# A change to a kernel

A Trainium2 kernel in raw Bass. Each change is traced through the code before it is run; then its result is given, and at the end why.

## The inputs

The reference program's inputs, by name, type and shape:

~~~text
x: float32 [4, 512, 512]
ctx_2048: float32 [4, 1601, 512]
L0_attn_Wi: float32 [512, 512]
L0_attn_Wf: float32 [512, 512]
L0_attn_Wg: float32 [512, 512]
L0_attn_Wo: float32 [512, 512]
L0_attn_gnorm_w: float32 [512]
L0_xattn_Wq: float32 [512, 512]
L0_xattn_Wk: float32 [512, 512]
L0_xattn_Wv: float32 [512, 512]
L0_ffn_w_ln1: float32 [512]
L0_ffn_wq: float32 [512, 512]
L0_ffn_bq: float32 [512]
L0_ffn_wk: float32 [512, 512]
L0_ffn_bk: float32 [512]
L0_ffn_wv: float32 [512, 512]
L0_ffn_bv: float32 [512]
L0_ffn_wo: float32 [512, 512]
L0_ffn_w_ln2: float32 [512]
L0_ffn_w_router: float32 [512, 8]
L0_ffn_w_gate_e: float32 [8, 512, 352]
L0_ffn_w_up_e: float32 [8, 512, 352]
L0_ffn_w_down_e: float32 [8, 352, 512]
L0_ffn_w_sh_gate: float32 [512, 1408]
L0_ffn_w_sh_up: float32 [512, 1408]
L0_ffn_w_sh_down: float32 [1408, 512]
L0_ffn_w_sh_eg: float32 [512, 1]
~~~

## The kernel

This version passes the check below. Parts that the changes do not touch are left out, as marked.

~~~python
import math
from contextlib import ExitStack
import numpy as np
import concourse.bass as bass
from concourse import mybir
F32 = mybir.dt.float32
F32R = mybir.dt.float32r
BF16 = mybir.dt.bfloat16
ALU = mybir.AluOpType
ACT = mybir.ActivationFunctionType
AX_X = mybir.AxisListType.X
P = 128
B, T, H = 4, 512, 512
KC = H // P
TT = T // P
N = 512
XH, XD = 32, 16
CTX = 1601
CT = -(-CTX // P)
LAST = CTX - (CT - 1) * P
HH = XH // 2
HG = 4
NG = HH // HG
SPLIT_ROWS = 6 * XD
SH, SD = 16, 32
NEXP, MI, SI = 8, 352, 1408
IT = [(0, 128), (128, 128), (256, 96)]
CHUNKS = (2, 1, 2, 2, 2, 2)
SW = max(CHUNKS) * P
assert sum(CHUNKS) * P == SI
UNIT_BUFS = 4
class Count:
    def __init__(self, eng, sem, base=0):
        self.eng, self.sem, self.base, self.n = eng, sem, base, 0
    def done(self, ins):
        ins.then_inc(self.sem, 1)
        self.n += 1
    def wait(self):
        self.eng.wait_ge(self.sem, self.base + self.n)
def apart(eng, sem, value, s_apart):
    eng.wait_ge(sem, value)
    eng.sem_inc(s_apart, 1)
def one(ap):
    return ap.rearrange("p o n -> p (o n)")
PASSED = []
class Memory:
    def __init__(self, nc, stack, tag=""):
        self.nc, self.stack, self.tag, self.sems = nc, stack, tag, []
        stack.callback(self.clear)
    def sb(self, name, shape, dt=F32):
        return self.stack.enter_context(self.nc.sbuf_tensor(self.tag + name, shape, dt))
    def banks(self):
        psum = self.stack.enter_context(self.nc.psum_tensor(self.tag + "psum", [P, 8, N], F32))
        return psum, [psum[:, i, :] for i in range(8)]
    def sem(self, *names):
        got = [self.nc.alloc_semaphore(self.tag + n) for n in names]
        self.sems += got
        return got if len(got) > 1 else got[0]
    def clear(self):
        PASSED.extend(self.sems)
    def clear_passed(self):
        if PASSED:
            self.nc.clear_and_free_semaphores(list(PASSED))
            PASSED.clear()
class Region:
    def __init__(self, nc, m, name, columns):
        self.nc, self.name, self.columns = nc, name, columns
        self.offset = -(-nc.sbuf_base // 32) * 32
        m.sb(name, [P, columns])
    def tile(self, name, at, *shape, dt=F32):
        assert at % 8 == 0 and at + math.prod(shape) <= self.columns
        return self.nc.alloc_sbuf_tensor_at(f"{self.name}_{name}", [P, *shape], dt, offset=self.offset + 4 * at)[:]
def identities(nc, ident, ident16):
    with ExitStack() as stack:
        s_id = Memory(nc, stack).sem("identity")
        block = stack.enter_context(nc.Block())
        @block.gpsimd
        def _(pool):
            for i, t in enumerate((ident, ident16)):
                pool.memset(t[:], 0.0).then_inc(s_id, 1)
                pool.wait_ge(s_id, 2 * i + 1)
                pool.affine_select(out=t[:], in_=t[:], compare_op=ALU.not_equal, fill=1.0, base=0,
                                   pattern=[[-1, P]], channel_multiplier=1).then_inc(s_id, 1)
def product3(pe, out, lhs_hi, lhs_lo, rhs_hi, rhs_lo, chunks, first=True, last=True):
    terms = [(a, b) for c in range(chunks) for a, b in ((lhs_hi, rhs_hi), (lhs_hi, rhs_lo), (lhs_lo, rhs_hi))]
    for i, (a, b) in enumerate(terms):
        c = i // 3
        mm = pe.matmul(out, a(c), b(c), start=first and i == 0, stop=last and i == len(terms) - 1)
    return mm
def keep_busy(pe, dst, ident, times):
    for _ in range(times):
        pe.transpose(dst[:, 0:P], ident[:], ident[:])
def batches(eng, batch):
    with eng.Fori(0, B - 1) as b:
        batch(b, False)
# ... lines 96 to 101 stand in the diff
        self.wq_hi, self.wq_lo = (E.tile(f"c_wq{i}", i * U, KC, H, dt=F32R) for i in range(2))
        self.w_hi, self.w_lo = (E.tile(f"c_w{i}", (2 + 2 * i) * U, KC, 2 * H, dt=F32R) for i in range(2))
        self.c_hi, self.c_lo = (E.tile(f"c_c{i}", 6 * U + i * 2 * KC * P, 2, KC, P, dt=F32R) for i in range(2))
        self.raw = E.tile("c_unit", 14 * U, UNIT_BUFS, H)
        self.c_raw = E.tile("c_raw", 15 * U, self.LOADED, KC, P)
        self.ms, self.rr = (E.tile(f"c_roots{i}", 16 * U + i * UNIT_BUFS * XH, UNIT_BUFS, XH) for i in range(2))
class LayerNorm:
    STEPS = 3 * TT
    def __init__(self, dve, X, row, tiles, own, s_ve, s_rstd, s_apart, b):
        self.dve, self.X, self.row, self.own, self.b = dve, X, row, own, b
        self.stats, self.mv, self.ve, self.rstd = tiles
        self.s_ve, self.s_rstd, self.s_apart = s_ve, s_rstd, s_apart
    def tile(self, t):
        return one(self.X[:, bass.ds(self.row(t), 1), :])
    def statistics(self, t):
        self.own.done(self.dve.bn_stats(self.stats[:, t, :], self.tile(t)))
    def variances(self):
        apart(self.dve, self.own.sem, self.own.base + self.own.n, self.s_apart)
        for t in range(TT):
            self.own.done(self.dve.bn_aggr(self.mv[:, t, :], self.stats[:, t, :]))
        self.own.wait()
        self.dve.tensor_scalar(self.ve[:], self.mv[:, :, 1], 1e-5, None, ALU.add).then_inc(self.s_ve, 1)
    def scale(self, s_each=None, ts=range(TT)):
        self.dve.wait_ge(self.s_rstd, self.b + 1)
        for t in ts:
            xt = self.tile(t)
            ins = self.dve.tensor_scalar(xt, xt, self.mv[:, t, 0:1], self.rstd[:, t:t + 1], ALU.subtract, ALU.mult)
            if s_each is None:
# ... lines 130 to 132 left out
        if s_each is None:
# ... lines 134 to 139 left out
def hgrn(nc, X, ident, d):
    with ExitStack() as stack:
        m = Memory(nc, stack, "r_")
        U = KC * H
        E = Region(nc, m, "E", 16 * U + 2 * UNIT_BUFS * XH)
        w_hi = [E.tile(f"w_hi{i}", at * U, KC, H, dt=F32R) for i, at in enumerate((0, 2, 4, 10))]
        w_lo = [E.tile(f"w_lo{i}", at * U, KC, H, dt=F32R) for i, at in enumerate((1, 3, 5, 11))]
        x_hi, x_lo = (E.tile(f"x{i}", at * U, 2, KC, T, dt=F32R) for i, at in enumerate((6, 8)))
        w_raw = [E.tile("w_raw0", 14 * U, KC, H), m.sb("w_raw1", [P, KC, H])]
        x_raw = E.tile("x_raw", 15 * U, KC, T)
        o_hi, o_lo = (E.tile(f"o{i}", at * U, KC, T, dt=F32R) for i, at in enumerate((12, 13)))
        ahead = CrossStart(E)
        gw = m.sb("gw", [P, KC])
        sq = m.sb("sq", [P, H])
        red = m.sb("red", [P, XH])
        sig = m.sb("sig", [P, 2, 4, T])
        v = m.sb("v", [P, T])
        o = m.sb("o", [P, 2, T])
        sg = m.sb("sg", [P, T])
        og = m.sb("og", [P, 2, T])
        osq = m.sb("osq", [P, T])
        sumsq = m.sb("sumsq", [P, 2, T])
        ones = m.sb("ones", [P, 1])
        half = m.sb("half", [P, XH])
        ms = m.sb("ms", [P, TT])
        rr = m.sb("rr", [P, TT])
        stats = m.sb("stats", [P, TT, 6])
        mv = m.sb("mv", [P, TT, 2])
        ve = m.sb("ve", [P, TT])
        rstd = m.sb("rstd", [P, TT])
# ... lines 170 to 176 stand in the diff
        s_piece = m.sem(*[f"piece{i}" for i in range(2 * KC)])
        s_wo, s_xhi0, s_xlo0 = m.sem("wo", "xhi0", "xlo0")
        s_whi, s_wlo, s_x, s_xhi, s_xlo = m.sem("whi", "wlo", "x", "xhi", "xlo")
        s_gate, s_sig, s_v, s_free, s_o = m.sem("gate", "sig", "v", "free", "o")
        s_og, s_ohi, s_olo, s_acc = m.sem("og", "ohi", "olo", "acc")
        s_y, s_ss, s_z, s_ms, s_r, s_ve, s_rstd = m.sem("y", "ss", "z", "ms", "r", "ve", "rstd")
        s_dve, s_pool, s_norm = m.sem("dve", "pool", "norm")
        s_wq, s_wqhi, s_wqlo, s_kv, s_kvhi, s_kvlo = m.sem("wq", "wqhi", "wqlo", "kv", "kvhi", "kvlo")
        s_c, s_chi, s_clo = m.sem(*[f"c{i}" for i in range(CrossStart.LOADED)]), m.sem("chi"), m.sem("clo")
        s_xt, s_xthi, s_xtlo, s_q, s_qraw, s_qms, s_qr = m.sem("xt", "xthi", "xtlo", "q", "qraw", "qms", "qr")
        m.clear_passed()
        block = stack.enter_context(nc.Block())
        order = ["L0_attn_Wi", "L0_attn_Wf", "L0_attn_Wg"]
        PIECES = [(0, 0), (0, 1), (1, 0), (1, 1), (2, 0), (2, 1), (0, 2), (1, 2), (2, 2), (0, 3), (1, 3), (2, 3)]
        split_before = lambda i, t: PIECES.index((i, t)) + 1
        raw_piece = lambda i, t: w_raw[i % 2][:, t, :].rearrange("p (k n) -> p k n", k=KC)
        GATES = 3 * KC
        place = lambda n, g: 2 * g + n if n < 2 else 3 * n + g
        def load_piece(eng, i, t):
            eng.dma_start(w_raw[i % 2][:, t, :], d[order[i]][t]).then_inc(s_piece[i % 2 * KC + t], 16)
        @block.sync
        def _(sp):
# ... lines 199 to 224 left out
            for n in range(ahead.LOADED):
                sp.dma_start(ahead.c_raw[:, n], d["ctxT"][0, n].rearrange("p (k t) -> p k t", k=KC)).then_inc(s_c[n], 16)
            for n in range(ahead.SPLIT, ahead.LOADED):
                sp.wait_ge(s_c[n], 16)
        @block.gpsimd
        def _(pool):
# ... lines 231 to 262 left out
            for i in range(ahead.ROOTS):
                pool.wait_ge(s_qms, i + 1)
                pool.tensor_tensor(ahead.rr[:, i], ahead.ms[:, i], half[:], ALU.pow).then_inc(s_qr, 1)
        @block.scalar
        def _(act):
            def split_piece(i, t):
                act.wait_ge(s_piece[i % 2 * KC + t], 32 if i == 2 else 16)
                act.activation(w_hi[i][:, :, t * P:(t + 1) * P], raw_piece(i, t), ACT.Copy).then_inc(s_whi, 1)
            def split_w(i):
                act.wait_ge(s_wo, 16)
                act.activation(w_hi[i][:], w_raw[i % 2][:], ACT.Copy).then_inc(s_whi, 1)
# ... lines 274 to 288 left out
            def sigmoids(n, js):
                for j in js:
                    g, s = ((0, 1.0), (1, 1.0), (1, -1.0), (2, 1.0))[j]
                    act.wait_ge(s_gate, place(n, g) + 1)
                    if n >= 2:
                        act.wait_ge(s_free, n - 1)
                    act.activation(sig[:, n % 2, j, :], gate_bank(n, g), ACT.Sigmoid, scale=s).then_inc(s_sig, 1)
            def high_queries(j):
# ... lines 297 to 299 left out
                act.activation(ahead.wq_hi[:, ks], w_raw[0][:, ks], ACT.Copy).then_inc(s_wqhi, 1)
            for n in range(B * KC):
# ... lines 302 to 321 left out
                if n == B * KC - 1:
                    act.wait_ge(s_kv, 16)
                    act.wait_ge(s_gate, GATES * B)
                    act.activation(ahead.w_hi[:, :, 0:H], w_raw[1][:], ACT.Copy).then_inc(s_kvhi, 1)
# ... lines 326 to 332 left out
            for i in range(TT):
                act.wait_ge(s_q, i + 1)
                act.activation(ahead.raw[:, i], query_bank[i], ACT.Copy).then_inc(s_qraw, 1)
                if i == 1:
                    for n in range(ahead.SPLIT):
                        act.wait_ge(s_c[n], 16)
                        act.wait_ge(s_gate, GATES * B)
                        act.activation(ahead.c_hi[:, n], ahead.c_raw[:, n], ACT.Copy).then_inc(s_chi, 1)
        @block.vector
        def _(dve):
            dve.memset(ones[:], 1.0).then_inc(s_const, 1)
            own = Count(dve, s_dve)
            def split_piece(i, t):
                ts = slice(t * P, (t + 1) * P)
                dve.wait_ge(s_whi, split_before(i, t))
                dve.tensor_tensor(w_lo[i][:, :, ts], raw_piece(i, t), w_hi[i][:, :, ts], ALU.subtract).then_inc(s_wlo, 1)
# ... lines 349 to 354 left out
            def split_w(i):
                dve.wait_ge(s_whi, len(PIECES) + 1)
                dve.tensor_tensor(w_lo[i][:], w_raw[i % 2][:], w_hi[i][:], ALU.subtract).then_inc(s_wlo, 1)
# ... lines 358 to 360 left out
            def low_queries(j):
                ks = slice(j * KC // 2, (j + 1) * KC // 2)
                dve.wait_ge(s_wqhi, j + 1)
                dve.tensor_tensor(ahead.wq_lo[:, ks], w_raw[0][:, ks], ahead.wq_hi[:, ks], ALU.subtract).then_inc(s_wqlo, 1)
            def gated(n):
                q, t = n % 2, n % KC
                dve.wait_ge(s_sig, n * 4 + 1)
                dve.tensor_tensor(v[:], gate_bank(n, 0), sig[:, q, 0, :], ALU.mult).then_inc(s_v, 1)
                dve.wait_ge(s_v, n + 1)
                dve.wait_ge(s_sig, n * 4 + 3)
# ... lines 371 to 377 left out
                dve.wait_ge(s_sig, n * 4 + 4)
                dve.tensor_tensor(sg[:], gate_bank(n, 2), sig[:, q, 3, :], ALU.mult).then_inc(s_free, 1)
                dve.wait_ge(s_o, n + 1)
                dve.wait_ge(s_free, n + 1)
# ... lines 382 to 389 left out
            def mean_square(i):
                dve.wait_ge(s_qraw, i + 1)
                own.done(dve.tensor_tensor(sq[:], ahead.raw[:, i], ahead.raw[:, i], ALU.mult))
# ... lines 393 to 395 left out
                dve.tensor_scalar(ahead.ms[:, i], red[:], 1.0 / XD, 1e-6, ALU.mult, ALU.add).then_inc(s_qms, 1)
            def low_weights(ks):
                dve.wait_ge(s_kvhi, 1)
                for k in ks:
                    dve.tensor_tensor(ahead.w_lo[:, k, 0:H], w_raw[1][:, k], ahead.w_hi[:, k, 0:H], ALU.subtract).then_inc(s_kvlo, 1)
            def low_context(n):
                dve.wait_ge(s_chi, n + 1)
                dve.tensor_tensor(ahead.c_lo[:, n], ahead.c_raw[:, n], ahead.c_hi[:, n], ALU.subtract).then_inc(s_clo, 1)
            def residual(b):
# ... lines 405 to 412 left out
                for t in range(TT):
                    dve.wait_ge(s_y, b * TT + t + 1)
                    dve.scalar_tensor_tensor(X[:, b * TT + t], y_bank[t % 2], rr[:, t:t + 1], X[:, b * TT + t], ALU.mult, ALU.add).then_inc(s_z, 1)
# ... lines 416 to 457 left out
        def _(pe):
            pe.wait_ge(s_const, 2)
            keep_busy(pe, ss_bank, ident, 44)
            def gate(n, g):
# ... lines 462 to 464 left out
                if old >= 0:
# ... lines 466 to 468 left out
                    elif og_ == 1:
                        pe.wait_ge(s_sig, 4 * on + 3)
                    else:
                        pe.wait_ge(s_free, on + 1)
# ... lines 473 to 476 left out
                for c in range(KC):
                    if n == 0 and g == 0:
                        pe.wait_ge(s_xlo0, c + 1)
                    mm = product3(pe, gate_bank(n, g), lambda _: w_hi[g][:, c, ts], lambda _: w_lo[g][:, c, ts],
                                  lambda _: x_hi[:, (b + 1) % 2, c, :], lambda _: x_lo[:, (b + 1) % 2, c, :], 1, first=c == 0, last=c == KC - 1)
                mm.then_inc(s_gate, 1)
            def project(b):
# ... lines 484 to 488 left out
                for t in range(TT):
                    last = pe.matmul(ss_bank[:, t:t + 1], sumsq[:, 1, t * P:(t + 1) * P], ones[:], start=t == 0, stop=True, skip_group_check=True)
                last.then_inc(s_ss, 1)
                pe.wait_ge(s_olo, b * KC + KC)
                pe.wait_ge(s_wlo, len(PIECES) + 1)
                for t in range(TT):
                    ts = slice(t * P, (t + 1) * P)
                    if b * TT + t >= 2:
                        pe.wait_ge(s_z, b * TT + t - 1)
                    product3(pe, y_bank[t % 2], lambda c: o_hi[:, c, ts], lambda c: o_lo[:, c, ts],
                             lambda c: w_hi[3][:, c, :], lambda c: w_lo[3][:, c, :], KC).then_inc(s_y, 1)
                    if b == 2:
                        turn(t)
            def turn(i):
                pe.wait_ge(s_norm, LayerNorm.STEPS)
                pe.wait_ge(s_ms, 3)
                if i:
                    pe.wait_ge(s_xtlo, i)
                for c in range(KC):
                    mm = pe.transpose(ss_bank[:, c * P:(c + 1) * P], X[:, i, c * P:(c + 1) * P], ident[:])
                mm.then_inc(s_xt, 1)
            def query(i):
                ts = slice(i * P, (i + 1) * P)
                pe.wait_ge(s_xtlo, i + 1)
                pe.wait_ge(s_wqlo, 2)
                if i < 2:
                    pe.wait_ge(s_sig, 4 * (B * KC - 1) - 1)
# ... lines 516 to 522 stand in the diff
                for n in range(2):
                    gate(n, g)
            for n in range(2, B * KC):
                for g in range(3):
                    gate(n, g)
                if n and n % KC == 0:
                    project(n // KC - 1)
            query(0)
            query(1)
# ... lines 532 to 539 stand in the diff
        self.kind, self.i, self.index, self.nth = kind, i, index, nth
        self.normalise = []
class Timeline:
    QT, KU = TT, -(-CT // 2)
    UPB = QT + 2 * KU
    JPB = QT + 2 * CT
    TILES = B * (XH // HG) * CT
    UNITS = 2 * TILES
    NQ = XH // HG
    FIRST = (0, 4, 8, CT)
    SECOND = (0, 4, CT)
    BEHIND = (CT - 1, CT - 1)
    EARLY = CT + 2
    QUARTERS = 4
    def __init__(self):
        self.items, self.nths, self.of = [], {"X": TT}, {}
        for key in self.first_half():
            self.put(*key)
        self.prologue = list(self.items)
        at = {p.index: p for p in self.items}
        for p in self.items:
            if p.kind == "T":
# ... lines 562 to 575 left out
    def first_half(self):
        q, kv, t = (lambda i: ("Q", i)), (lambda i: ("KV", i)), (lambda i: ("T", i))
# ... lines 578 to 584 left out
    def kind_of(self, job):
# ... lines 586 to 588 left out
        return "KV", b * 2 * CT + j - TT
# ... lines 590 to 602 left out
    def softmax(self):
        blocks = -(-self.UNITS // 3)
        sums, apart_, fill, done_at = [], [], [], {}
        heavy = [(h, *key) for h in range(1, 2 * B) for key in
                 ([("Q", h // 2 * TT + j) for j in range(TT)] if h % 2 == 0 else []) + [("KV", h * CT + lt) for lt in range(CT)]]
# ... lines 608 to 675 left out
        assert not heavy and not turns and not xs and not later
        self.ahead = put_at["T", B * self.UPB - 1] + 2
        for h in range(1, 2 * B):
            last = put_at["T", self.unit_of("KV", h * CT + CT - 1)]
            assert last <= edge(h) - 4, (h, last, edge(h))
        keys_at = lambda q: put_at["T", self.unit_of("KV", q // 4 * CT + CT - 1)]
        load_at = {q: max(done_at[q - 2] + 1, keys_at(q) if q % 4 == 0 else 0) for q in range(2, B * self.NQ)}
        return sums, apart_, fill, load_at
def cross_attention(nc, X, regions, first, begun, ident, d):
# ... lines 685 to 689 left out
    CB, PB, RB, VB = 4, 3, 4, 6
# ... lines 691 to 698 left out
    with ExitStack() as stack:
        m = Memory(nc, stack, "c_")
        R, S, A, Q = regions
        sw_hi, sw_lo, h_hi, h_lo, qk_hi, qk_lo = first
        N = Region(nc, m, "N", 2 * UNIT_BUFS * XH)
        assert (begun.offset, begun.offset + 64 * KC * H) == (R.offset, N.offset)
        w_hi, w_lo, wq_hi, wq_lo = begun.w_hi, begun.w_lo, begun.wq_hi, begun.wq_lo
# ... lines 706 to 712 left out
        c_raw, raw = begun.c_raw, begun.raw
        assert (CB, RB) == (begun.LOADED, UNIT_BUFS)
# ... lines 715 to 721 left out
        c_hi, c_lo = begun.c_hi, begun.c_lo
        sq = m.sb("sq", [P, H])
        red = m.sb("red", [P, XH])
        ms, rr = begun.ms, begun.rr
# ... lines 726 to 741 left out
        psum, bank = m.banks()
        score_banks = [psum[:, 2 * i:2 * i + 2, :] for i in range(3)]
        o_bank = bank[6]
        bank_of = lambda piece: bank[(piece.index - len(line.prologue)) % 8] if piece.index < len(line.prologue) else bank[7]
        s_apart = m.sem("apart")
        s_const, s_w, s_whi, s_wlo, s_warm = m.sem("const", "w", "whi", "wlo", "warm")
        s_c, s_chi, s_clo = m.sem(*[f"c{i}" for i in range(CB)]), m.sem("chi"), m.sem("clo")
# ... lines 749 to 760 left out
        block = stack.enter_context(nc.Block())
        last_products = line.of["KV", 2 * B * CT - 1]
        last_turn = line.of["T", B * line.UPB - 1]
        LOADS = 16 * (HG + HG // 2 + 1)
        def load_ctx(eng, n):
            eng.wait_ge(s_clo, n - CB + 1)
            eng.dma_start(c_raw[:, n % CB], d["ctxT"][n // CT // 2, n % CT].rearrange("p (k t) -> p k t", k=KC)).then_inc(s_c[n % CB], 16)
        @block.sync
        def _(sp):
            def store_keys(piece):
                _, h, first, tiles = line.parts(piece.i)
# ... lines 772 to 774 left out
                for r, part in enumerate((t_hi, t_lo)):
                    sp.dma_start(kd[h // 2, c:c + 2, :, r, first * P:(first + tiles) * P].rearrange("c p n -> p c n"),
                                 part[:, u % 2, :, 0:tiles * P].bitcast(F32)).then_inc(s_kst[u % 2], 16)
# ... lines 778 to 782 left out
            def store_queries(b, c):
                sp.wait_ge(s_t, line.of["T", b * line.UPB + TT - 1].nth)
                for a, part in enumerate((q_hi, q_lo)):
                    sp.dma_start(qd[b, c, :, :, a, :], part[:, c].bitcast(F32).unsqueeze(1).to_broadcast([P, 2, T])).then_inc(s_qst[c], 16)
            def store(piece):
                if piece.kind == "T" and line.parts(piece.i)[0] == "K":
                    store_keys(piece)
                if piece.kind == "KV":
# ... lines 791 to 800 left out
            def load_quad(q, first, last, s_done):
# ... lines 802 to 805 left out
                if first == 0:
# ... lines 807 to 809 left out
                for i in range(VB + 1):
                    tiles = [n for n in range(h * CT + last) if v_buf(n) == i]
                    if tiles:
                        sp.wait_ge(s_vst[i], 16 * len(tiles))
                sp.dma_start(vq[:, buf, first:last].rearrange("p l h e -> p l (h e)"), vd[b, :, first:last, g * HG * VW:(g + 1) * HG * VW]).then_inc(s_done, 16)
                for i in range(2):
                    units = [u for u in range(h * KU + -(-last // 2)) if u % 2 == i]
                    sp.wait_ge(s_kst[i], 32 * len(units))
                for i, x in pairs:
                    rows = kd[b, c, x * XD:(x + 2) * XD, :, first * P:last * P].rearrange("p r n -> (p r) n")
                    for a in range(2):
                        sp.dma_start(kq[a:P:2, buf, i, first * P:last * P].bitcast(F32), rows).then_inc(s_done, 16)
            sp.dma_start(w_raw[:], d["WkvT"][:, H:2 * H].rearrange("(k p) n -> p k n", p=P)).then_inc(s_w, 16)
            pieces = [(line.FIRST[i], line.FIRST[i + 1]) for i in range(3)]
            def first_quads(piece):
                for i, (a, z) in enumerate(pieces):
                    if (piece.kind, piece.i) == ("T", line.unit_of("KV", z - 1)):
# ... lines 827 to 829 left out
                for i, tile in enumerate(line.BEHIND):
                    if (piece.kind, piece.i) == ("T", line.unit_of("KV", tile)):
# ... lines 832 to 835 left out
            for k in range(BLOCKS):
# ... lines 837 to 844 left out
                if k == line.ahead:
# ... lines 846 to 854 left out
                if k == line.ahead + 10:
# ... lines 856 to 859 left out
        def _(pool):
# ... lines 861 to 865 left out
            def split(job):
# ... lines 867 to 869 left out
                pool.tensor_copy(c_hi[:, job % 2], c_raw[:, n % CB]).then_inc(s_chi, 1)
                pool.wait_ge(s_chi, n + 1)
                pool.tensor_tensor(c_lo[:, job % 2], c_raw[:, n % CB], c_hi[:, job % 2], ALU.subtract).then_inc(s_clo, 1)
# ... lines 873 to 881 left out
            pool.sem_inc(s_r, begun.ROOTS)
            for piece in line.items:
                if piece.kind in ("Q", "KV"):
                    if line.ends(piece.kind, piece.i) and piece.index >= begun.ROOTS:
                        root(line.unit_of(piece.kind, piece.i))
                    job = line.job_of(piece.kind, piece.i) + 2
                    if job < B * line.JPB and line.kind_of(job)[0] == "KV" and line.kind_of(job)[1] >= line.EARLY:
                        split(job)
                if piece is line.fill[7]:
# ... lines 891 to 893 left out
                if piece is last_turn:
# ... lines 895 to 917 left out
        def _(act):
            def high_part(n):
                job = line.job_of("KV", n)
# ... lines 921 to 923 left out
                act.activation(c_hi[:, job % 2], c_raw[:, n % CB], ACT.Copy).then_inc(s_chi, 1)
            act.wait_ge(s_const, 1)
            act.activation(first_exp[:], half[:, 0:1], ACT.Exp).then_inc(s_warm, 1)
            act.sem_inc(s_chi, begun.SPLIT)
            for n in range(line.EARLY):
                if n == 4:
                    act.wait_ge(s_w, 16)
                    act.activation(w_hi[:, :, H:2 * H], w_raw[:], ACT.Copy).then_inc(s_whi, 1)
# ... lines 932 to 934 left out
                piece = line.of["KV", n]
                unit, src = line.unit_of("KV", n), bank_of(piece)
# ... lines 937 to 950 left out
        def _(dve):
# ... lines 952 to 969 left out
            def split_low(n):
                job = line.job_of("KV", n)
                dve.wait_ge(s_chi, n + 1)
                dve.tensor_tensor(c_lo[:, job % 2], c_raw[:, n % CB], c_hi[:, job % 2], ALU.subtract).then_inc(s_clo, 1)
            def low_weights(i):
                ks = slice(i * KC // 2, (i + 1) * KC // 2)
                dve.wait_ge(s_whi, 1)
                dve.tensor_tensor(w_lo[:, ks, H:2 * H], w_raw[:, ks], w_hi[:, ks, H:2 * H], ALU.subtract).then_inc(s_wlo, 1)
            def take(piece, early, units):
                i, src = piece.i, bank_of(piece)
                if piece.kind != "KV" or not early:
                    dve.wait_ge(s_put, piece.index + 1)
                if piece.kind == "X":
# ... lines 983 to 986 left out
                    own.done(dve.tensor_copy(c_hi[:, job % 2], chunks))
                    own.wait()
                    dve.tensor_tensor(c_lo[:, job % 2], chunks, c_hi[:, job % 2], ALU.subtract).then_inc(s_x, 1)
# ... lines 990 to 994 left out
                if piece.kind == "KV" and not early:
                    unit = line.unit_of("KV", i)
# ... lines 997 to 1003 left out
                if piece.kind == "KV" and early and 2 <= i < line.EARLY - 2:
# ... lines 1005 to 1055 left out
                if piece.kind in ("Q", "KV") and line.ends(piece.kind, i) and piece.index >= begun.MEANS and (piece.kind, i) != ("KV", CT - 1):
                    if piece.kind == "KV":
                        dve.wait_ge(s_k, i + 1)
                    mean_square(line.unit_of(piece.kind, i))
                if piece.kind == "Q" and early and i == TT - 1:
                    split_low(TT - 2)
                    normalise(begun.ROOTS)
# ... lines 1063 to 1082 left out
            dve.sem_inc(s_ms, begun.MEANS)
            dve.sem_inc(s_clo, begun.SPLIT)
            dve.sem_inc(s_wlo, 1)
            dve.wait_ge(s_const, 4)
            for piece in line.prologue:
                take(piece, True, piece.normalise)
                if piece.kind == "KV" and piece.i in (5, 6):
                    low_weights(piece.i - 5)
                if (piece.kind, piece.i) == ("T", line.unit_of("KV", 7)):
                    dve.wait_ge(s_k, CT)
                    mean_square(line.unit_of("KV", CT - 1))
            norm, normed = None, 0
            for k in range(BLOCKS + 3):
# ... lines 1096 to 1122 left out
                self_attention_ahead(k - line.ahead)
        @block.tensor
        def _(pe):
            def emptied(piece):
                if piece.kind == "KV":
# ... lines 1128 to 1133 left out
                        pe.wait_ge(s_qb, piece.nth // line.QUARTERS)
                else:
                    pe.wait_ge({"X": s_x, "Q": s_q, "T": s_t, "O": s_o}[piece.kind], piece.nth)
            def put(piece):
                i, dst = piece.i, bank_of(piece)
                if piece.index >= len(line.prologue):
                    emptied(line.items[piece.index - 1])
                elif piece.index >= 8:
                    emptied(line.items[piece.index - 8])
                if piece.kind == "X":
                    if i >= (B - 1) * TT:
                        pe.wait_ge(s_norm, LayerNorm.STEPS)
                    for c in range(KC):
                        mm = pe.transpose(dst[:, c * P:(c + 1) * P], X[:, i, c * P:(c + 1) * P], ident[:])
                if piece.kind in ("Q", "KV"):
                    buf = line.job_of(piece.kind, i) % 2
                    lhs = (lambda c: c_hi[:, buf, c, :], lambda c: c_lo[:, buf, c, :])
                    if piece.kind == "Q":
                        pe.wait_ge(s_x, i + 1)
                        rhs = (lambda c: wq_hi[:, c, :], lambda c: wq_lo[:, c, :])
                    else:
                        s = i // CT % 2
# ... lines 1156 to 1162 stand in the diff
                    if what[0] == "Q":
                        for c in range(KC):
                            mm = pe.transpose(dst[:, c * P:(c + 1) * P], raw[:, i % RB, c * P:(c + 1) * P], ident[:])
                    else:
                        for x in range(what[3]):
                            for c in range(2):
                                at = (c * what[3] + x) * P
                                mm = pe.transpose(dst[:, at:at + P], raw[:, i % RB, x * HD + c * P:x * HD + (c + 1) * P], ident[:])
                if piece.kind == "H":
                    pe.wait_ge(s_xs, TT)
                    for t in range(TT):
                        mm = pe.transpose(dst[:, t * P:(t + 1) * P], xs[:, t, i * P:(i + 1) * P], ident[:])
                if piece.kind == "A":
                    nth, part = divmod(i, line.QUARTERS)
                    step, i = divmod(nth, 2)
                    fs = slice(step * P, (step + 1) * P)
                    pe.wait_ge(s_slo, i + 1)
                    pe.wait_ge(s_hlo, KC)
                    mm = product3(pe, dst[:], lambda _: sw_hi[i][:, part, fs], lambda _: sw_lo[i][:, part, fs],
                                  lambda _: h_hi[:, part, :], lambda _: h_lo[:, part, :], 1, first=part == 0, last=part == KC - 1)
                if piece.kind == "O":
                    pe.wait_ge(s_oc, i + 1)
                    for t in range(TT):
                        mm = pe.transpose(dst[:, t * P:(t + 1) * P], oT[:, t * P:(t + 1) * P], ident[:])
# ... lines 1187 to 1228 left out
            keep_busy(pe, bank[0], ident, 10)
WR, LG = 72, 16
def first_step(regions):
    R, S, _, Q = regions
    w_hi = [R.tile(f"s_hi{i}", 2 * i * KC * H, KC, H, dt=F32R) for i in range(3)]
    w_lo = [R.tile(f"s_lo{i}", (2 * i + 1) * KC * H, KC, H, dt=F32R) for i in range(3)]
    h_hi, h_lo = (S.tile(f"s_h{i}", i * KC * T, KC, T, dt=F32R) for i in range(2))
    qk_hi, qk_lo = (Q.tile(f"s_qk{i}", i * 4 * T, 2, 2, T, dt=F32R) for i in range(2))
    return w_hi, w_lo, h_hi, h_lo, qk_hi, qk_lo
def experts_input(regions):
    R, _, A, _ = regions
# ... lines 1240 to 1249 left out
class Item:
    def __init__(self, kind, n, i, index, nth, bank, old):
        self.kind, self.n, self.i, self.index, self.nth, self.bank, self.old = kind, n, i, index, nth, bank, old
HEADS_AT_ONCE = P // SD
# ... lines 1254 to 1260 left out
class Steps:
    N = B * KC
    def __init__(self):
# ... lines 1264 to 1267 left out
        for n in range(self.N):
# ... lines 1269 to 1271 left out
            for r in range(NR):
# ... lines 1273 to 1278 left out
                if r < 2 and n + 2 < self.N:
# ... lines 1280 to 1284 left out
                if n == self.N - 2 and r == 2:
                    product("G", 1, 0)
                if n == self.N - 1:
# ... lines 1288 to 1302 left out
            if n + 1 < self.N:
                self.turn.append(self.item("T", n + 1, 0))
        self.ahead = [self.item("G", B - 2, k) for k in range(KC)]
        self.last = [self.item("O", B - 1, t) for t in range(TT)]
# ... lines 1307 to 1312 left out
    def item(self, kind, n, i):
        nth = self.counts[kind] = self.counts.get(kind, 0) + 1
        if kind == "G" and n >= B - 2:
            bank = i
        elif kind == "R" and n == B - 1:
            bank = HEADS_AT_ONCE
        else:
            bank = 6 + self.spare % 2
            self.spare += 1
        self.items.append(Item(kind, n, i, len(self.items), nth, bank, self.user.get(bank)))
        self.user[bank] = self.items[-1]
# ... lines 1324 to 1326 left out
def self_attention(nc, X, regions, first, ahead, hx, slots, ident, ident16, d):
# ... lines 1328 to 1331 left out
    STEPS = line.N
    widths = (T, T, T - ROUNDS[2][0] * P)
    with ExitStack() as stack:
        m = Memory(nc, stack, "s_")
        R, S, A, Q = regions
        w_hi, w_lo, h_hi, h_lo, qk_hi, qk_lo = first
        U = Region(nc, m, "U", 8 * KC * MI)
        up_hi, up_lo = (U.tile(f"s_up{i}", i * 4 * KC * MI, 2, 2, KC, MI, dt=F32R) for i in range(2))
        AREA, FULL = 2 * KC * MI, KC * H
        areas = U.tile("s_areas", 0, 4, AREA)
        w_hi, w_lo = w_hi + [U.tile("s_w_hi3", AREA, KC, H, dt=F32R)], w_lo + [U.tile("s_w_lo3", 3 * AREA, KC, H, dt=F32R)]
        x_in = [R.tile(f"s_in{i}", i * KC * H, TT, H) for i in (4, 5)]
        (g_hi, g_lo), (up_raw, wr, wr_hi, wr_lo, logit, w2) = ahead
# ... lines 1345 to 1368 left out
        psum, bank = m.banks()
        s_apart = m.sem("apart")
        s_bank, o_bank, sum_bank = bank[0:HPC], bank[4], bank[5]
        bank_of = lambda item: bank[item.bank]
# ... lines 1373 to 1381 left out
        s_in, s_ahead, s_wrhi, s_wr = m.sem("in0", "in1"), m.sem("ahead"), m.sem("wrhi"), m.sem("wr")
# ... lines 1383 to 1388 left out
        block = stack.enter_context(nc.Block())
        @block.sync
        def _(sp):
            sp.dma_start(wo_raw, d["wo"].rearrange("(k p) n -> p k n", p=P)).then_inc(s_w, 16)
            for dst, src in ((bqk[:], d["bqk"]), (sin, d["sin"].rearrange("p (a n) -> p a n", a=2)), (cos, d["cos"]), (w1[:], d["w1"]), (bv[:], d["bv"])):
                sp.dma_start(dst, src).then_inc(s_ld, 16)
# ... lines 1395 to 1465 left out
        def _(act):
# ... lines 1467 to 1527 left out
            act.activation(w_hi[3], wo_raw, ACT.Copy).then_inc(s_whi, 1)
# ... lines 1529 to 1531 left out
            for n in range(STEPS):
# ... lines 1533 to 1536 left out
                for r in range(NR):
                    act.wait_ge(s_st, n * NR + r + 1)
                    act.wait_ge(s_pv, n * NR + r)
                    act.activation(pT[:, 0, :, 0:widths[r]], psum[:, 0:HPC, 0:widths[r]], ACT.Exp, scale=SCALE).then_inc(s_ex, 1)
# ... lines 1541 to 1560 left out
            for t in range(TT):
# ... lines 1562 to 1564 left out
                take(line.ahead[t])
# ... lines 1566 to 1575 left out
        def _(dve):
# ... lines 1577 to 1587 left out
            def take(item):
# ... lines 1589 to 1600 left out
                if item.kind == "O":
# ... lines 1602 to 1609 left out
                    if item.n == B - 1:
                        dve.wait_ge(s_put, line.ahead[-1].index + 1)
# ... lines 1612 to 1628 left out
            def maximum(n, r):
# ... lines 1630 to 1634 left out
                for at, t in zip((0, BESIDE), MAXIMA[r]):
                    dve.reduce_max(topx[:, t // 2, t % 2, ::SD], psum[:, 0:HPC, at:at + (t + 1) * P], AX_X).then_inc(s_top, 1)
# ... lines 1637 to 1647 left out
            dve.tensor_tensor(w_lo[3], wo_raw, w_hi[3], ALU.subtract).then_inc(s_wlo, 1)
# ... lines 1649 to 1714 left out
            for item in line.last[0:1] + line.ahead[0:2] + line.last[1:2] + line.ahead[2:4] + line.last[2:3]:
# ... lines 1716 to 1720 left out
            take(line.last[3])
# ... lines 1722 to 1730 left out
        def _(pe):
            rows = [slice(SD * j, SD * j + SD) for j in range(HPC)]
            def put(item, part=None):
                dst = bank_of(item)
                if item.old and part != 1:
# ... lines 1736 to 1739 left out
                k0, chunks = {None: (0, KC), 0: (0, KC - 1), 1: (KC - 1, 1)}[part]
                ends = {"first": part != 1, "last": part != 0}
                h = (lambda k: h_hi[:, k0 + k, :], lambda k: h_lo[:, k0 + k, :])
                if item.kind == "H":
                    pe.wait_ge(s_xs, line.root("H", n) * TT + TT)
                    for t in range(TT):
                        mm = pe.transpose(dst[:, t * P:(t + 1) * P], xs[:, t, i * P:(i + 1) * P], ident[:])
                if item.kind == "A":
# ... lines 1748 to 1750 left out
                    mm = product3(pe, dst, lambda k: w_hi[i][:, k0 + k, fs], lambda k: w_lo[i][:, k0 + k, fs], *h, chunks, **ends)
                if item.kind == "V":
                    if n:
                        pe.wait_ge(s_hlo, n * KC)
                    mm = product3(pe, dst, lambda k: h_hi[:, k0 + k, ts], lambda k: h_lo[:, k0 + k, ts],
                                  lambda k: w_hi[2][:, k0 + k, :], lambda k: w_lo[2][:, k0 + k, :], chunks, **ends)
                if item.kind == "O":
                    pe.wait_ge(s_wlo, 1)
                    pe.wait_ge(s_alo, (n + 1) * KC + (i if n == B - 1 else 0))
                    at = lambda k: (n * KC + k0 + k) % RING
                    mm = product3(pe, dst, lambda k: a_hi[:, at(k), ts], lambda k: a_lo[:, at(k), ts],
                                  lambda k: w_hi[3][:, k0 + k, :], lambda k: w_lo[3][:, k0 + k, :], chunks, **ends)
                if item.kind == "G":
# ... lines 1764 to 1768 left out
                    for t in range(TT):
                        mm = pe.transpose(dst[:, t * P:(t + 1) * P], src[:, t, i * P:(i + 1) * P], ident[:])
                if item.kind == "R":
                    pe.wait_ge(s_wr, 1)
                    for k in range(KC):
                        pe.wait_ge(s_glo, n * KC + k + 1)
                        mm = product3(pe, dst[0:WR, :], lambda _: wr_hi[:, k, :], lambda _: wr_lo[:, k, :],
                                      lambda _: g_hi[n][:, k, :], lambda _: g_lo[n][:, k, :], 1, first=k == 0, last=k == KC - 1)
                if item.kind == "L":
                    pe.wait_ge(s_lt, n + 1)
                    for t in range(TT):
                        mm = pe.transpose(dst[:, t * LG:(t + 1) * LG], turned[n % 2][0:LG, t * P:(t + 1) * P], ident[0:LG, 0:LG])
                if item.kind == "T":
                    pe.wait_ge(s_top, (n + 1) * TT)
                    for t in range(TT):
                        mm = pe.transpose(dst[:, t * P:(t + 1) * P], topx[:, t // 2, t % 2, :], ident[:])
                if part != 0:
                    mm.then_inc(s_put, 1)
            def maxima(n, r):
                p, ts = n % 2, MAXIMA[r]
                first, wide = ts[0] * P, len(ts)
                for j in range(HPC):
                    pe.matmul(s_bank[j][:, first:first + wide * P], ident16[:], neg[:, 0:wide, :].rearrange("p a n -> p (a n)"), start=True, stop=False, skip_group_check=True)
# ... lines 1792 to 1838 left out
            for n in range(STEPS):
                more = n + 1 < STEPS
                for r in range(NR):
# ... lines 1842 to 1851 left out
                    for item in early:
                        put(item, 0 if item is parted else None)
# ... lines 1854 to 1865 left out
            for item in line.ahead + line.last + line.between:
# ... lines 1867 to 1869 left out
            for t in range(TT):
# ... lines 1871 to 1874 left out
                for item in line.behind:
                    mm = pe.transpose(bank_of(item)[:, t * P:(t + 1) * P], xs[:, t, item.i * P:(item.i + 1) * P], ident[:])
# ... lines 1877 to 1899 left out
class Pass:
    def __init__(self, p, stage, group=None, tile=None):
        self.p, self.stage, self.group, self.tile = p, stage, group, tile
        self.shared = tile is None
# ... lines 1904 to 1919 left out
def moe(nc, X, regions, ahead, begun, hx, slots, ident, d, out):
# ... lines 1921 to 1927 left out
    first = [next(x.p for x in passes if x.stage == w) for w in range(stages)]
# ... lines 1929 to 1933 left out
    routed = lambda w: unit_of(w) is None
# ... lines 1935 to 1940 left out
    with ExitStack() as stack:
        m = Memory(nc, stack, "m_")
        R, S, A, Q = regions
        (h_hi, h_lo), (up_raw, _, _, _, logit, w2) = ahead
# ... lines 1945 to 1953 left out
        U = Region(nc, m, "U", 8 * KC * MI)
        offset, up_hi, up_lo = begun
        assert U.offset == offset
# ... lines 1957 to 1960 left out
        before = m.sb("before", [P, NEXP, NEXP])
# ... lines 1962 to 1999 left out
        _, bank = m.banks()
        s_apart = m.sem("apart")
        gu_bank = [(bank[0], bank[1]), (bank[2], bank[3])]
        y_bank = bank[4:8]
        pre_bank, tot_bank = bank[6], bank[7]
        t_bank = [bank[6], bank[7]]
# ... lines 2006 to 2012 left out
        s_gu, s_sig, s_t1, s_a, s_ahi, s_alo, s_y, s_x = m.sem("gu", "sig", "t1", "a", "ahi", "alo", "y", "x")
# ... lines 2014 to 2016 left out
        s_shift, s_last, s_scaled = m.sem("shift", "last", "scaled")
        s_ve, s_rstd, s_fin, s_out, s_own2 = m.sem("ve", "rstd", "fin", "out", "own2")
        m.clear_passed()
        block = stack.enter_context(nc.Block())
# ... lines 2021 to 2146 left out
        def _(act):
            def split_up(w, j):
# ... lines 2149 to 2152 left out
                if w >= 2:
                    act.wait_ge(s_gu, 2 * base(first[w - 1]))
                act.activation(up_hi[:, w % 2, j, :, 0:cols(w)], up_raw[:, j, :, 0:cols(w)], ACT.Copy).then_inc(s_uphi[j], 1)
            def split_down(w):
# ... lines 2157 to 2160 left out
                if w:
                    act.wait_ge(s_y, ysub(first[w]))
# ... lines 2163 to 2181 left out
            for x in passes:
# ... lines 2183 to 2185 left out
                def sigmoid(i):
# ... lines 2187 to 2190 left out
                    act.activation(sig[0:rows, 0:width], gu_bank[n % 2][0][0:rows, 0:width], ACT.Sigmoid).then_inc(s_sig, 1)
# ... lines 2192 to 2201 left out
                def results():
                    for s in range(prev.subs):
# ... lines 2204 to 2207 left out
                        act.activation(ys[:, n % NY], y_bank[s], ACT.Copy).then_inc(s_ye, 1)
                fresh = first[w] == p and w + 1 < stages
# ... lines 2210 to 2231 left out
                if first[w] == p and w and x.shared:
# ... lines 2233 to 2255 left out
        def _(dve):
# ... lines 2257 to 2264 left out
            def gated(x, i, half=None):
                n, rows, width = base(x.p) + i, x.chunks[i][1], x.across
                if half != 1:
                    dve.wait_ge(s_sig, n + 1)
# ... lines 2269 to 2398 left out
            def shared_down(x, only=None):
                for t in range(TT) if only is None else (only,):
# ... lines 2401 to 2404 left out
                    dve.scalar_tensor_tensor(X[:, q, :], y_bank[t], shared_w[:, q:q + 1], X[:, q, :], ALU.mult, ALU.add).then_inc(s_x, 1)
# ... lines 2406 to 2420 left out
            for x in passes:
                p, w = x.p, x.stage
                prev = passes[p - 1] if p else None
                fresh = first[w] == p and w + 1 < stages
# ... lines 2425 to 2458 left out
                if first[w] == p and w and x.shared:
# ... lines 2460 to 2492 left out
        def _(pe):
            def turn(tile):
# ... lines 2495 to 2499 left out
                for k in range(KC):
                    for s in range(passes[R0 + tile].subs):
                        tr = pe.transpose(t_bank[k // 2][:, (k % 2) * TW + s * P:(k % 2) * TW + (s + 1) * P],
                                          hs[:, tile % 2, s, k * P:(k + 1) * P], ident[:])
                    if k % 2:
                        tr.then_inc(s_tt, 1)
            def turn_act(n):
                pe.wait_ge(s_a, n + 1)
                for i in range(NI):
                    mm = pe.transpose(gu_bank[n % 2][0][:, i * P:(i + 1) * P], act_f[:, i * P:(i + 1) * P], ident[:])
                mm.then_inc(s_turned, 1)
            def down(x):
# ... lines 2512 to 2515 left out
                for t in range(x.subs):
                    ts = slice(t * P, (t + 1) * P)
                    if prev is None:
# ... lines 2519 to 2525 left out
                    for i, (r0, rows) in enumerate(x.inner):
                        for a, w in ((a_hi, dn_hi), (a_hi, dn_lo), (a_lo, dn_hi)):
                            mm = pe.matmul(y_bank[t], a[0:rows, p % 2, i, ts], w[0:rows, i, :], start=k == 0, stop=k == 3 * len(x.inner) - 1)
                            k += 1
                    mm.then_inc(s_y, 1)
            for x in passes:
# ... lines 2532 to 2540 left out
                if x.turned:
                    n = base(p)
                    pe.wait_ge(s_a, n - 1)
                    for j in range(2):
                        product3(pe, gu_bank[n % 2][j][:, 0:MI], lambda c: hi[:, c, 0:P], lambda c: lo[:, c, 0:P],
# ... lines 2546 to 2551 left out
                for i, (r0, rows) in enumerate(x.chunks):
# ... lines 2553 to 2557 left out
                    for j in range(2):
# ... lines 2559 to 2564 left out
                        product3(pe, gu_bank[n % 2][j][0:rows, 0:x.width],
# ... lines 2566 to 2568 left out
                        down(passes[p - 1])
                    if i == 1:
                        if p == 0:
                            pe.wait_ge(s_mask, 1)
                            pe.wait_ge(s_const, 12)
                            pe.matmul(pre_bank[:, 0:P], lower[:], mask[:].rearrange("p e t -> p (e t)"), start=True, stop=True).then_inc(s_pre, 1)
                            pe.matmul(tot_bank[:, 0:P], ones[:], mask[:].rearrange("p e t -> p (e t)"), start=True, stop=True).then_inc(s_pre, 1)
            x, p = passes[NP - 1], NP - 1
            pe.wait_ge(s_dnlo, x.stage + 1)
            for i, (r0, rows) in enumerate(x.chunks):
                pe.wait_ge(s_alo, base(p) + i + 1)
                for t in range(TT):
                    if i == 0:
                        pe.wait_ge(s_x, xsub(p - 1) + t + 1)
                    ts = slice(t * P, (t + 1) * P)
                    for a, w in ((a_hi, dn_hi), (a_hi, dn_lo), (a_lo, dn_hi)):
                        mm = pe.matmul(y_bank[t], a[0:rows, p % 2, i, ts], w[0:rows, i, :],
                                       start=i == 0 and a is a_hi and w is dn_hi, stop=i == len(x.chunks) - 1 and a is a_lo)
                    if i == len(x.chunks) - 1:
                        mm.then_inc(s_y, 1)
def program(nc, d, out, stop_after=9):
    with ExitStack() as stack:
        m = Memory(nc, stack)
        stack.callback(nc.all_engine_barrier)
        stack.callback(m.clear_passed)
        X = m.sb("X", [P, B * TT, H])
        ident = m.sb("ident", [P, P])
        ident16 = m.sb("ident16", [P, P], BF16)
        identities(nc, ident, ident16)
        begun = hgrn(nc, X, ident, d)
        regions = [Region(nc, m, name, n * KC * H) for name, n in (("R", 6), ("S", 2), ("A", 6), ("Q", 2))]
        first = first_step(regions)
        ahead = experts_input(regions), experts_start(regions)
        if stop_after > 1:
            cross_attention(nc, X, regions, first, begun, ident, d)
        if stop_after > 2:
            hx = nc.dram_tensor("hx", (B * T, H), F32).ap()
            slots = nc.dram_tensor("slots", (SLOTS, H), F32).ap()
            weights = self_attention(nc, X, regions, first, ahead, hx, slots, ident, ident16, d)
        if stop_after > 3:
            moe(nc, X, regions, ahead, weights, hx, slots, ident, d, out)
            return
        s_out = m.sem("out")
        block = stack.enter_context(nc.Block())
        @block.sync
        def _(sp):
            sp.dma_start(out.rearrange("b (t p) n -> p (b t) n", p=P), X[:]).then_inc(s_out, 16)
            sp.wait_ge(s_out, 16)
def lay_out(i):
    c = np.ascontiguousarray
# ... lines 2619 to 2637 left out
    a["bqk"] = c(np.stack([ffn["bq"].reshape(KC, P).T, ffn["bk"].reshape(KC, P).T], 1))
# ... lines 2639 to 2641 left out
    def units(w, across):
# ... lines 2643 to 2648 left out
        return np.stack(out)
    layers = lambda g, u, n, width: c(np.stack([g, u], 1).reshape(n, 2, KC, P, width).transpose(0, 1, 3, 2, 4).reshape(n * 2 * P, KC * width))
# ... lines 2651 to 2673 left out
~~~

## The check

Each version is built for the chip and then run in the instruction-level simulator with its race detector on. The run must end, and the outputs must be finite and agree with the reference within bounds. A version can fail by a data race, a semaphore race, a deadlock, NaN or inf, wrong values, a read of memory that it has not written, or a refusal by the build. The simulator fills memory that was never written with NaN and refuses most reads of bytes that still belong to an earlier tile.

## Change 1, to the kernel above

~~~diff
--- before.py
+++ after.py
@@ -96,6 +96,7 @@
     batch(B - 1, True)
 class CrossStart:
     LOADED, SPLIT, MEANS, ROOTS = 4, 2, 3, 2
+    KEY_BANK, KEY_CHUNKS = 1, KC // 2
     def __init__(self, E):
         U = KC * H
         self.offset = E.offset
@@ -170,7 +171,9 @@
         _, bank = m.banks()
         gate_bank = lambda n, g: bank[(3 * n + g) % 5]
         y_bank, ss_bank = bank[5:7], bank[7]
-        query_bank = [gate_bank(B * KC - 2, 1), gate_bank(B * KC - 2, 2), gate_bank(B * KC - 1, 0), gate_bank(B * KC - 1, 1)]
+        query_bank = [gate_bank(B * KC - 2, 1), gate_bank(B * KC - 2, 2), gate_bank(B * KC - 1, 0), gate_bank(B * KC - 1, 2)]
+        key_bank = gate_bank(B * KC - 1, 1)
+        assert key_bank is bank[ahead.KEY_BANK]
         s_apart = m.sem("apart")
         s_const, s_gw, s_X = m.sem("const", "gw", "X")
         s_xk = m.sem(*[f"x0_{k}" for k in range(KC)])
@@ -516,7 +519,8 @@
                     pe.wait_ge(s_free, B * KC - 1)
                 else:
                     pe.wait_ge(s_v, B * KC)
-                    pe.wait_ge(s_sig, 4 * B * KC - 1)
+                    pe.wait_ge(s_sig, 4 * B * KC)
+                    pe.wait_ge(s_free, B * KC)
                 product3(pe, query_bank[i], lambda c: x_hi[:, 1, c, ts], lambda c: x_lo[:, 1, c, ts],
                          lambda c: ahead.wq_hi[:, c, :], lambda c: ahead.wq_lo[:, c, :], KC).then_inc(s_q, 1)
             for g in range(3):
@@ -532,8 +536,11 @@
             project(B - 1)
             query(2)
             query(3)
+            pe.wait_ge(s_clo, 1)
+            pe.wait_ge(s_kvlo, KC)
+            product3(pe, key_bank, lambda c: ahead.c_hi[:, 0, c, :], lambda c: ahead.c_lo[:, 0, c, :],
+                     lambda c: ahead.w_hi[:, c, 0:H], lambda c: ahead.w_lo[:, c, 0:H], ahead.KEY_CHUNKS, last=False)
             pe.wait_ge(s_z, B * TT)
-            keep_busy(pe, y_bank[0], ident, 10)
     return ahead
 class Piece:
     def __init__(self, kind, i, index, nth):
@@ -1156,7 +1163,9 @@
                         pe.wait_ge(s_wlo, 1 + 2 * s)
                         pe.wait_ge(s_clo, i + 1)
                         rhs = (lambda c: w_hi[:, c, s * H:(s + 1) * H], lambda c: w_lo[:, c, s * H:(s + 1) * H])
-                    mm = product3(pe, dst[:], *lhs, *rhs, KC)
+                    k0 = begun.KEY_CHUNKS if (piece.kind, i) == ("KV", 0) else 0
+                    assert not k0 or dst is bank[begun.KEY_BANK]
+                    mm = product3(pe, dst[:], *(lambda c, part=part: part(k0 + c) for part in lhs + rhs), KC - k0, first=k0 == 0)
                 if piece.kind == "T":
                     pe.wait_ge(s_kn, i + 1)
                     what = line.parts(i)
~~~

### Trace

1. The hunks, in order.
 - `CrossStart` gains `KEY_BANK, KEY_CHUNKS = 1, KC // 2`, that is 1 and 2.
 - `query_bank[3]` moves from `gate_bank(15, 1)` to `gate_bank(15, 2)`. `key_bank = gate_bank(15, 1)` appears, with an assert.
 - `query(i)` for i >= 2 waits for `s_sig` at 64 rather than 63, and also for `s_free` at 16.
 - After `query(3)`, PE waits for `s_clo` 1 and `s_kvlo` 4, then runs two chunks (six matmuls) of KV 0 into bank 1 with `last=False`. The ten `keep_busy` transposes into bank 5 go.
 - In `put`, KV 0 runs chunks 2 and 3 with `first=False`, and an assert ties its bank to bank 1.

2. Bank arithmetic, by `bank[(3 * n + g) % 5]`.
 - (14,1) gives 43 % 5 = 3, (14,2) gives 4, (15,0) gives 0, (15,2) gives 2 and (15,1) gives 1.
 - The four queries now hold banks 3, 4, 0, 2, and the key product holds bank 1, all distinct. Banks 5 and 6 are `y_bank`, and 7 is `ss_bank`.
 - `gate_bank` returns an element of the list `bank`, so `key_bank is bank[1]` is true by identity.

3. Are the old readers of bank 2 finished before query(3) starts there?
 - Gate (15,2) is read by ACT in `sigmoids` with j = 3 and by DVE in `sg[:], gate_bank(n, 2), sig[:, q, 3, :]`, which does `then_inc(s_free, 1)`.
 - There are 16 steps of four sigmoids, so `s_sig` ends at 64. `s_free` ends at 16.
 - The new waits ask for exactly the full counts, so both readers are done. For query(2) in bank 0, the readers are sigmoid j = 0 and the `s_v` instruction; `s_v` 16 stays and `s_sig` 64 covers the other.

4. Can the stronger waits hang? `query(2)` comes after `project(B - 1)`, whose products wait for `s_olo` at 16, the low halves of the last step's gated outputs. Those follow gated(15), which needs all its sigmoids and `s_free` 16. The new waits are already met in substance, and nothing upstream depends on query(2).

5. Are the old readers of bank 1 finished before the key product? Gate (15,1) feeds j = 1 and j = 2 in the printed code. PE has passed `s_sig` 64 in query(2), so those ACT reads are complete. The printed DVE lines read only gates 0 and 2; lines 371 to 377 are left out, but `s_free` 16 is the last printed gate read in DVE's program. The bank is free as far as the printed lines show.

6. Who writes the operands of the key product?
 - `ahead.w_hi[:, c, 0:H]` is written by ACT with `s_kvhi`. `low_weights` waits for that and increments `s_kvlo` once per k, so 4 means all four low parts, with the high part behind them.
 - `ahead.c_hi[:, 0]` is written by ACT with `s_chi`. `low_context(0)` waits for `s_chi` 1 and increments `s_clo`. Value 1 means tile 0 is complete in both parts.
 - Both counters have one incrementing engine in the printed lines, so no semaphore race follows. The calls are left out, but cross attention credits them with `dve.sem_inc(s_clo, begun.SPLIT)` and `dve.sem_inc(s_wlo, 1)`.

7. Does the operand memory overlap anything live? U is KC*H = 2048 columns. `w_hi` takes 2U to 4U, `w_lo` 4U to 6U, and `c_hi` with `c_lo` 6U to 7U (1024 each). The queries read `x_hi[:, 1]` at 7U. The last projection reads `w_hi[3]`, `w_lo[3]` and the o tiles at 10U to 14U. The new reads touch only finished data. Operands are F32R SBUF tiles, 128 by 128 and 128 by 512; the output is one fp32 bank.

8. Is there a cycle through DVE? PE waits for `s_clo` and `s_kvlo` before waiting for `s_z`. DVE may run `low_context` after residual(B - 1), which needs `s_y` from `project(B - 1)`, or after `mean_square`, which needs queries. All of those are already ahead on PE. ACT splits context after i == 1, needing `s_q` 2. No engine needs the key product inside this block, so no cycle closes.

9. Is the split sum the same sum?
 - In `hgrn`, terms run over c = 0, 1 with `start` only on the first matmul. The group stays open.
 - In `put`, k0 = 2, so `part(k0 + c)` gives chunks 2 and 3; `KC - k0` is 2 and `first` is False. No start is set, and stop falls on the sixth matmul. Together there are 12 terms, the former set in the former order.
 - The generator binds `part=part` per lambda, and k0 is used at once. `lhs + rhs` joins two pairs of tuples in the order product3 takes.
 - The buffer is `job_of("KV", 0) % 2`. By `b * 2 * CT + j - TT`, KV 0 is job 4, so buffer 0, which matches `c_hi[:, 0]`. Column slice s = 0 is 0:H on both sides.

10. Do the written bits and data survive between the stages? The Trainium skill's PSUM page says a `first_mm` matmul clears the bits of its own bank only, that bits belong to physical PSUM, and that nothing resets them within a process. The key product's start clears bank 1 and sets bits on all 512 columns and four quadrants. The next start must not hit bank 1 before KV 0. Prologue banks go by index modulo 8, so pieces within seven indices before KV 0 use other banks; the printed index thresholds suggest that KV 0 comes early. `first_half` and the head of the PE loop in cross attention are left out.

11. Does the new bank assert hold? `bank_of` gives `(index - len(prologue)) % 8`. With 4 Q, 15 KV, 4 query turns and 4 key units the prologue would be 27 pieces, so bank 1 needs KV 0 at index 4 (4 - 27 = -23, which is 1 modulo 8). The order itself is in lines left out, so this is not shown either way. A mismatch would stop the build at the assert.

12. Is the accumulation a read under another name? The first half is written through "r_psum" and continued through "c_psum". Both are [P, 8, N] over all eight banks, so bank 1 has the same address. The printed lines clear no PSUM between them. How the builder or the simulator treats an open group across two PSUM tensors is not shown, and this is the riskiest point.

13. Ordering across the stage boundary: the key matmuls carry no semaphore. The next writer of bank 1 is PE itself, and the TensorE page states that matmuls start and complete in program order. Consumers wait for `s_put` on KV 0's last matmul, which follows both halves.

14. The removed `keep_busy` wrote bank 5 and incremented nothing. No wait goes with it; a later group in bank 5 starts afresh.

15. Weighing: no race, hang or wrong term was found. The riskiest access is the startless matmul on bank 1 in cross attention, closed by the bank assert, the surviving bits and PE program order. What remains open is the left-out index order and the change of PSUM tensor. The forecast is a pass, with moderate confidence.

Verdict before the run: it passes the check (chance of passing: 69 in 100).

### Result

The version read memory that it had not written, or went out of bounds.

~~~text
RuntimeError: Attempt to read data for psum tensor c_psum (id: 2) accessed memory that's potentially conflicting with
  - r_psum (line 53, 
~~~

## Trying a fix

Step 12 found it: KV 0's startless matmul goes through `c_psum`, while the bytes of bank 1 are `r_psum`'s. The message names both and is cut after "line 53,". A repair must give both stages one PSUM tensor, freed before `self_attention` allocates.

~~~diff
--- before.py
+++ after.py
@@ -139,5 +139,5 @@
         self.variances()
         self.scale()
-def hgrn(nc, X, ident, d):
+def hgrn(nc, X, shared_banks, ident, d):
     with ExitStack() as stack:
         m = Memory(nc, stack, "r_")
@@ -169,5 +169,5 @@
         ve = m.sb("ve", [P, TT])
         rstd = m.sb("rstd", [P, TT])
-        _, bank = m.banks()
+        _, bank = shared_banks
         gate_bank = lambda n, g: bank[(3 * n + g) % 5]
         y_bank, ss_bank = bank[5:7], bank[7]
@@ -689,5 +689,5 @@
         load_at = {q: max(done_at[q - 2] + 1, keys_at(q) if q % 4 == 0 else 0) for q in range(2, B * self.NQ)}
         return sums, apart_, fill, load_at
-def cross_attention(nc, X, regions, first, begun, ident, d):
+def cross_attention(nc, X, shared_banks, regions, first, begun, ident, d):
     line = Timeline()
     NQ, KU, TILES, UNITS = line.NQ, line.KU, line.TILES, line.UNITS
@@ -747,5 +747,5 @@
         ve = m.sb("ve", [P, TT])
         rstd = m.sb("rstd", [P, TT])
-        psum, bank = m.banks()
+        psum, bank = shared_banks
         score_banks = [psum[:, 2 * i:2 * i + 2, :] for i in range(3)]
         o_bank = bank[6]
@@ -2605,10 +2605,13 @@
         ident16 = m.sb("ident16", [P, P], BF16)
         identities(nc, ident, ident16)
-        begun = hgrn(nc, X, ident, d)
+        shared = stack.enter_context(ExitStack())
+        shared_banks = Memory(nc, shared, "rc_").banks()
+        begun = hgrn(nc, X, shared_banks, ident, d)
         regions = [Region(nc, m, name, n * KC * H) for name, n in (("R", 6), ("S", 2), ("A", 6), ("Q", 2))]
         first = first_step(regions)
         ahead = experts_input(regions), experts_start(regions)
         if stop_after > 1:
-            cross_attention(nc, X, regions, first, begun, ident, d)
+            cross_attention(nc, X, shared_banks, regions, first, begun, ident, d)
+        shared.close()
         if stop_after > 2:
             hx = nc.dram_tensor("hx", (B * T, H), F32).ap()
~~~

Both halves of KV 0 now address bank 1 of `rc_psum`, so the accumulation continues in its own tensor. All eight banks are returned by `shared.close()` before the later stages call `m.banks()`, so PSUM never holds two such tensors. The old message may still hide a fault: a start in bank 1 between the halves. The passed bank assert and PE program order weigh for a pass. Chance of passing: 85 in 100.

The patched version passed the check.

The run confirms that one tensor across both stages removes the refusal, and that no other fault stopped the simulated run; the patched version was not run on a chip. The patch removes the ownership fault that the check reports: bank, order and arithmetic stay, and nothing of the change is given up. Both versions run the same matmuls on the same PSUM bytes, so the patch quiets the check and changes nothing that a chip would compute. The words "A repair must" reach too far for "freed before `self_attention` allocates": that stage and `moe` could take the shared tensor instead of calling `m.banks()`. They also reach too far for "one PSUM tensor": the first half could be copied to SBUF and added later, so that no group stays open across the stages.

## Why change 1 failed

A matmul without start accumulates where the written bits are set, so there it reads its destination, and the check refuses that read when the bytes still belong to an earlier tile. Before the change each Q and KV product in `put` started its own group, so the printed products never read what hgrn had left.

On a chip (not run) the PSUM page says that the bits belong to physical PSUM, that tensors aliasing a bank share them, and that nothing resets data or bits within a process. The bytes would be the same, so only the checker objects, provided no left-out prologue start hits that bank first.

The trace in hindsight. Step 12 found the exact place and called it "the riskiest point", but left it open as "not shown". It asked whether the accumulation is a read and did not answer, although the check printed above says that most reads of an earlier tile's bytes are refused, and `self.tag + "psum"` with the tags "r_" and "c_" makes two tensors.

Step 10 used the chip's rule on surviving bits to support a simulator verdict; the rule is right for the chip but does not settle the check. Step 15 then called the startless matmul's risk closed by the bank assert, the surviving bits and PE program order. None of these settles who owns the bytes, and the same step still listed the change of PSUM tensor as open when it forecast a pass. Step 11's bank question was left open; the failing version already got past the build to a simulator message, and the patched version keeps the same assert and builds.

To carry over. When a PSUM accumulation is split across two stages, check that both halves go through one live tensor: a matmul without start counts as a read where the written bits are set, and there this simulator refuses it under a new tensor's name even at the same address.
